# A change to a kernel

A Trainium2 kernel in raw Bass. Each change is traced through the code before it is run; then its result is given, and at the end why.

## The inputs

From the reference program:

~~~python
kernel_name = 'mk_flamingo_gated_d1_seqx_r8_4a287d'
~~~

The reference program's inputs, by name, type and shape:

~~~text
x: float32 [8, 128, 256]
ctx_2048: float32 [8, 128, 256]
g_xattn: float32 [1]
g_ffn: float32 [1]
L0_xattn_ssm_kernel: float32 [16, 256]
L0_xattn_D: float32 [16]
L0_ffn_gating_w: float32 [256, 8]
L0_ffn_w1: float32 [8, 256, 1024]
L0_ffn_b1: float32 [8, 1024]
L0_ffn_w2: float32 [8, 1024, 256]
L0_ffn_b2: float32 [8, 256]
~~~

## The kernel

This version passes the check below. Parts that the changes do not touch are left out, as marked.

~~~python
from contextlib import ExitStack
import concourse.bass as bass
from concourse import mybir
F32 = mybir.dt.float32
F32R = mybir.dt.float32r
F16 = mybir.dt.float16
BF16 = mybir.dt.bfloat16
I32 = mybir.dt.int32
U32 = mybir.dt.uint32
ALU = mybir.AluOpType
ACT = mybir.ActivationFunctionType
AX_X = mybir.AxisListType.X
P = 128
HEAD_DIM = 8
TOP_K = 2
LN_EPS = 1e-5
NORM_EPS = 1e-8
OUT_OF_BOUNDS = 8192.0
def wait_for(engine, semaphore, value):
    if not isinstance(value, int) or value > 0:
        engine.wait_ge(semaphore, value)
def build_gated_block(nc, x, ctx, g_xattn, g_ffn, ssm_kernel, D_skip, gating_w, w1, b1, w2, b2, out):
    B, S, DM = x.shape
    H, L = ssm_kernel.shape
    E, _, HID = w1.shape
    HALVES = DM // P
    T = B * S
    CAP = -(-T * TOP_K * 5 // (E * 4))
    SLOTS = E * CAP
    TILES = SLOTS // P
    PAIRS = E // 2
    TPP = TILES // PAIRS
    CH = HID // P
    KVW = B * HEAD_DIM * HEAD_DIM
    HEAD_RING = 4
    KV_RING = 4
    SKEW = 2
    PROD_RING = 8
    SUM_LAG = 2
    HB = HEAD_DIM // 2
    HEAD_LOOPS = H // HEAD_RING
    GB = B // 2
    ENDS = 4
    EB = B // ENDS
    assert S == P and H * HEAD_DIM == P and L == DM and HALVES == 2 and KVW == 512
    assert 2 * CAP == TPP * P and TPP == 5 and CH == 8
    ROW = P + L
    skewed = nc.dram_tensor("skewed_kernels", (H, P * (ROW + 1)), F32, kind="Internal").ap()
    tokens_dram = nc.dram_tensor("tokens_dram", (T, DM), F32, kind="Internal").ap()
    picks_dram = nc.dram_tensor("picks_dram", (TOP_K * T, DM), F32, kind="Internal").ap()
    with ExitStack() as stack:
        def sb(name, shape, dt=F32):
            return stack.enter_context(nc.sbuf_tensor(name, shape, dt))
        def ps(name, shape, dt=F32):
            return stack.enter_context(nc.psum_tensor(name, shape, dt))
        def sem(name):
            return stack.enter_context(nc.semaphore(name))
        x_sb = sb("x_sb", [P, B, DM])
        ctx_sb = sb("ctx_sb", [P, B, DM])
        xn_sb = sb("xn_sb", [P, B, DM])
        ctxT = sb("ctxT", [P, HALVES, B, P])
        qT = sb("qT", [P, HALVES, B, P])
        attnT = sb("attnT", [P, HALVES, B, P])
# ... lines 64 to 68 left out
        ident = sb("ident", [P, P])
# ... lines 70 to 83 left out
        NR = TOP_K * B
        POOL_HOTS = 4
# ... lines 86 to 89 left out
        before = sb("before", [P, P], BF16)
# ... lines 91 to 97 left out
        onehot = sb("onehot", [P, B, TOP_K, E])
        taken = sb("taken", [P, B, E], BF16)
        before_me = sb("before_me", [P, B, TOP_K, E])
        position = sb("position", [P, B, TOP_K])
        dropped = sb("dropped", [P, B, TOP_K])
        slot = sb("slot", [P, B, TOP_K])
        slot_i = sb("slot_i", [P, B, TOP_K], I32)
        slot_tile_i = sb("slot_tile_i", [P, B, TOP_K], I32)
        slot_col_i = sb("slot_col_i", [P, B, TOP_K], I32)
        slot_col = sb("slot_col", [P, B, TOP_K])
        weight = sb("weight", [P, B, TOP_K])
        tile_hot = sb("tile_hot", [P, NR, TILES])
        tile_ids = sb("tile_ids", [P, NR, TILES], F16)
        col_hot = sb("col_hot", [P, NR, P], F16)
        table_a = sb("table_a", [P, TILES])
        table_b = sb("table_b", [P, TILES])
        table_c = sb("table_c", [P, TILES])
        source_row = sb("source_row", [P, TILES], U32)
        target_row = sb("target_row", [P, TILES], U32)
        w_raw = [[sb(f"w{m}_raw{a}", [P, HALVES * HID]) for m in (1, 2)] for a in range(2)]
        w_hi = [[sb(f"w{m}_hi{a}", [P, HALVES * HID], F32R) for m in (1, 2)] for a in range(2)]
        w_lo = [[sb(f"w{m}_lo{a}", [P, HALVES * HID], F32R) for m in (1, 2)] for a in range(2)]
        def in_columns(t, width, n):
            return [t[:, i * width:(i + 1) * width] for i in range(n)]
        kv = [t.rearrange("p (k c) -> p k c", k=HALVES)
# ... lines 123 to 131 left out
        HR = 4
        hid_hi = [sb(f"hid_hi{i}", [P, CAP], F32R) for i in range(HR)]
        hid_lo = [sb(f"hid_lo{i}", [P, CAP], F32R) for i in range(HR)]
        outT = qT[:].rearrange("p k b c -> p (k b c)")[:, 0:HALVES * 2 * CAP].rearrange("p (k s) -> p k s", k=HALVES)
        rows = kv_space[:, 0:TPP * DM].rearrange("p (t d) -> p t d", t=TPP)
        zeros = sb("zeros", [P, DM])
        picks = [ctx_sb[:], attnT[:].rearrange("p k b c -> p (k b c)").rearrange("p (b d) -> p b d", b=B)]
        bank = [ps(f"bank{i}", [P, 512]) for i in range(8)]
        conv_bank = bank[0:4]
        turn_bank = [bank[4], bank[5], bank[2], bank[3]]
        x2_bank = [bank[6], bank[7], bank[4], bank[5]]
        gate_bank = bank[0]
        pos_bank = bank[1]
# ... lines 145 to 148 left out
        def by_pair(t):
            return t.rearrange("p (b j i) -> p b j i", b=B, j=HEAD_DIM)
        def queries(h, half):
            return qT[:, half, :, bass.ds(HEAD_DIM * h, HEAD_DIM)].unsqueeze(2).broadcast_to(
                [P, B, HEAD_DIM, HEAD_DIM])
        QUADS = [(slice(None), slice(None), slice(0, HB), slice(0, HEAD_DIM)),
                 (slice(None), slice(None), slice(HB, HEAD_DIM), slice(HB, HEAD_DIM))]
        POOL_ITEM = 3
        POOL_LAG = 2
# ... lines 158 to 202 left out
        rows_known = sem("rows_known")
# ... lines 204 to 214 left out
        hid_hi_ready = sem("hid_hi_ready")
        hid_lo_ready = sem("hid_lo_ready")
        outT_ready = sem("outT_ready")
        out_turned = sem("out_turned")
        row_ready = sem("row_ready")
        scattered = sem("scattered")
        zeroed = sem("zeroed")
        picks_zeroed = sem("picks_zeroed")
        picks_loaded = [sem(f"picks_loaded{q}") for q in range(ENDS)]
        first_added = sem("first_added")
        result_ready = sem("result_ready")
        stored = sem("stored")
        in_bank = [turn_in, back_bank]
        def row_bank(t, alone):
            return turn_in if alone and t % 2 else back_bank
        INPUTS_AT = (2, 6)
        SPLITS_AT = 2
        PIECES = 4
        PW = HALVES * HID // PIECES
        def w1_block(t, k, c):
            return t[:, k * HID + c * P:k * HID + (c + 1) * P]
        def w2_block(t, c, m):
            return t[:, c * DM + m * P:c * DM + (m + 1) * P]
        block = stack.enter_context(nc.Block())
        @block.sync
        def _(sp):
            sp.dma_start(kern_sb[:, P:P + L], ssm_kernel).then_inc(kern_loaded, 16)
            sp.dma_start(D_sb[:], D_skip.rearrange("(h a) -> h a", a=1)).then_inc(kern_loaded, 16)
            for q in range(2):
                part = slice(q * GB, (q + 1) * GB)
                sp.dma_start(x_sb[:, part, :], x[part].rearrange("b s d -> s b d")).then_inc(x_loaded[q], 16)
            for q in range(2):
                part = slice(q * GB, (q + 1) * GB)
                sp.dma_start(ctx_sb[:, part, :], ctx[part].rearrange("b s d -> s b d")).then_inc(ctx_loaded[q], 16)
            sp.wait_ge(kern_padded, 1)
            def skew(n):
                heads = slice(SKEW * n, SKEW * (n + 1))
                dst = bass.AP(skewed.tensor, SKEW * n * P * (ROW + 1),
                              [[P * (ROW + 1), SKEW], [ROW + 1, P], [1, ROW]])
                sp.dma_start(dst, kern_sb[heads, :].unsqueeze(1).broadcast_to([SKEW, P, ROW])
                             ).then_inc(kern_in_dram[n], 16)
            def load_toeplitz(j, ring):
                for i in range(HEAD_RING):
                    if isinstance(j, int) and i % SKEW == 0:
                        sp.wait_ge(kern_in_dram[(HEAD_RING * j + i) // SKEW], 16)
                    if ring:
                        sp.wait_ge(kv_used, HEAD_RING * (j - 1) + i + 1)
                    src = skewed[bass.ds(HEAD_RING * j + i, 1), 0:P * ROW].rearrange("a (m l) -> (a m) l", m=P)
                    sp.dma_start(toep[i][:], src[:, P:P + L]).then_inc(toep_loaded[i], 16)
            skew(0)
            skew(1)
# ... lines 266 to 278 left out
            def load_weights(g, a):
                n = 2 * g + a
                sp.dma_start(w_raw[a][0][:].rearrange("p (k h) -> p k h", k=HALVES),
                             w1[bass.ds(n, 1)].rearrange("e (k p) h -> p (e k) h", p=P)
                             ).then_inc(w_loaded[a][0], 16)
                sp.dma_start(w_raw[a][1][:].rearrange("p (c d) -> p c d", c=CH),
                             w2[bass.ds(n, 1)].rearrange("e (c p) d -> p (e c) d", p=P)
                             ).then_inc(w_loaded[a][1], 16)
            for n in range(4, H // SKEW):
                sp.wait_ge(kern_in_dram[n], 16)
            with sp.Fori(2, HEAD_LOOPS) as j:
                load_toeplitz(j, True)
            load_weights(0, 0)
            sp.wait_ge(zeroed, 1)
            for k in range(TOP_K):
                sp.dma_start(picks_dram[k * T:(k + 1) * T].rearrange("(b s) d -> s b d", s=S),
                             zeros[:].unsqueeze(1).broadcast_to([P, B, DM])
                             ).then_inc(picks_zeroed, 16)
            for q in range(2):
                part = slice(q * GB, (q + 1) * GB)
                sp.wait_ge(xn_ready[q], GB)
                sp.dma_start(tokens_dram.rearrange("(b s) d -> s b d", s=S)[:, part, :], xn_sb[:, part, :]
                             ).then_inc(xn_stored, 16)
            sp.wait_ge(summed, HALVES * H)
            load_weights(0, 1)
            with sp.Fori(1, PAIRS) as g:
                for a in range(2):
                    sp.wait_ge(w1_lo_ready, PIECES * (2 * g + a - 1))
                    sp.wait_ge(w2_lo_ready, PIECES * (2 * g + a - 1))
                    load_weights(g, a)
            sp.wait_ge(scattered, 16 * TILES)
            for q in range(ENDS):
                part = slice(q * EB, (q + 1) * EB)
                for k in range(TOP_K):
                    src = picks_dram[k * T:(k + 1) * T].rearrange("(b s) d -> s b d", s=S)
                    sp.dma_start(picks[k][:, part, :], src[:, part, :]).then_inc(picks_loaded[q], 16)
            for q in range(ENDS):
                part = slice(q * EB, (q + 1) * EB)
                sp.wait_ge(result_ready, EB * (q + 1))
                sp.dma_start(out[part].rearrange("b s d -> s b d"), xn_sb[:, part, :]).then_inc(stored, 16)
            sp.wait_ge(stored, 16 * ENDS)
        @block.gpsimd
        def _(pool):
            nc.gpsimd.memset(ident[:], 0.0).then_inc(pool_step, 1)
            nc.gpsimd.memset(ones[:], 1.0).then_inc(pool_step, 1)
            pool.wait_ge(pool_step, 2)
            nc.gpsimd.affine_select(out=ident[:], in_=ident[:], pattern=[[-1, P]], compare_op=ALU.not_equal,
                                    fill=1.0, base=0, channel_multiplier=1).then_inc(consts_made, 1)
            nc.gpsimd.affine_select(out=before[:], in_=ones[:], pattern=[[1, P]], compare_op=ALU.is_gt,
                                    fill=0.0, base=0, channel_multiplier=-1).then_inc(consts_made, 1)
            nc.gpsimd.iota(expert_iota[:], [[1, E]], base=0, channel_multiplier=0,
                           allow_small_or_imprecise_dtypes=True).then_inc(consts_made, 1)
            nc.gpsimd.iota(tile_iota[:], [[1, TILES]], base=0, channel_multiplier=0,
                           allow_small_or_imprecise_dtypes=True).then_inc(consts_made, 1)
            nc.gpsimd.iota(col_iota[:], [[1, P]], base=0, channel_multiplier=0,
                           allow_small_or_imprecise_dtypes=True).then_inc(consts_made, 1)
            nc.gpsimd.iota(item_id[:], [[S, B], [T, TOP_K]], base=1, channel_multiplier=1,
                           allow_small_or_imprecise_dtypes=True).then_inc(consts_made, 1)
            nc.gpsimd.memset(minus_half[:], -0.5).then_inc(pool_step, 1)
            nc.gpsimd.memset(ones_f, 1.0).then_inc(consts_made, 1)
            nc.gpsimd.memset(zeros[:], 0.0).then_inc(zeroed, 1)
            def make_kv(j, first):
                for i in range(HEAD_RING):
                    h = HEAD_RING * j + i
                    if not first or i >= KV_RING:
                        pool.wait_ge(kv_used, h - KV_RING + 1)
                    for half in range(HALVES):
                        if first and i == 0:
                            pool.wait_ge(turn_out, 2 * (half + 1))
                        c = ctxT[:, half, :, bass.ds(HEAD_DIM * h, HEAD_DIM)]
                        quads = by_pair(kv[i % KV_RING][:, half, :])
# ... lines 350 to 357 left out
                        if half == 0 and HALVES * (i - POOL_LAG) + 1 == POOL_ITEM:
                            k = POOL_ITEM % PROD_RING
                            pool.wait_ge(conv_kept, HALVES * (h - POOL_LAG + 1))
                            nc.gpsimd.tensor_tensor(by_pair(prod[k]), by_pair(prod[k]), queries(h - POOL_LAG, 1),
                                                    ALU.mult).then_inc(pool_multiplied, 1)
            def inverse_deviation(count):
                pool.wait_ge(variance_ready, count)
                group = slice(GB * ((count - 1) % 2), GB * ((count - 1) % 2 + 1))
                nc.gpsimd.tensor_tensor(rstd[:, group], rstd[:, group], minus_half[:, group], ALU.pow
                                        ).then_inc(rstd_ready, 1)
            pool.wait_ge(pool_step, 3)
            inverse_deviation(1)
            inverse_deviation(2)
# ... lines 371 to 373 left out
            def w2_piece(n, a, q):
                pool.wait_ge(w_hi_ready, 2 * PIECES * n + PIECES + q + 1)
                cols = slice(q * PW, (q + 1) * PW)
                nc.gpsimd.tensor_tensor(w_lo[a][1][:, cols], w_raw[a][1][:, cols],
                                        w_hi[a][1][:, cols].bitcast(F32), ALU.subtract).then_inc(w2_lo_ready, 1)
            last_token = nc.gpsimd.to_reg(T - 1)
            last_pick = nc.gpsimd.to_reg(TOP_K * T - 1)
            def gather(g, tiles):
                for t in tiles:
                    nc.gpsimd.indirect_dma_start(
                        gathered[:, t, :], None, tokens_dram,
                        bass.IndirectOffsetOnAxis(ap=source_row[:, TPP * g + t:TPP * g + t + 1], axis=0),
                        bounds_check=last_token, oob_is_err=False).then_inc(gather_a if t < 3 else gather_b, 16)
            def scatter(g, t):
                pool.wait_ge(row_ready, TPP * g + t + 1)
                nc.gpsimd.indirect_dma_start(
                    picks_dram, bass.IndirectOffsetOnAxis(ap=target_row[:, TPP * g + t:TPP * g + t + 1], axis=0),
                    rows[:, t, :], None,
                    bounds_check=last_pick, oob_is_err=False).then_inc(scattered, 16)
            for q in range(2):
                inverse_deviation(3 + q)
                pool.wait_ge(rstd_ready, 3 + q)
                part = slice(q * GB, (q + 1) * GB)
                nc.gpsimd.tensor_tensor(shift[:, part], neg_mean[:, part], rstd[:, part], ALU.mult
                                        ).then_inc(shift_ready, 1)
            for q in range(PIECES):
                w2_piece(0, 0, q)
            pool.wait_ge(slot_col_ready, 1)
            for r in range(NR - POOL_HOTS, NR):
                nc.gpsimd.tensor_scalar(col_hot[:, r, :], col_iota[:], slot_col[:, r // TOP_K, r % TOP_K:r % TOP_K + 1], None,
                                        ALU.is_equal).then_inc(pool_hots, 1)
            pool.wait_ge(xn_stored, 16 * 2)
            pool.wait_ge(rows_known, 2)
            gather(0, range(TPP))
            pool.wait_ge(picks_zeroed, 16 * TOP_K)
            for g in range(PAIRS):
                for q in range(PIECES):
                    if g > 0 and q < TPP - 2:
                        scatter(g - 1, 2 + q)
                    w2_piece(2 * g + 1, 1, q)
                if g < PAIRS - 1:
                    pool.wait_ge(in_turned, HALVES * (2 * g + 2))
                    gather(g + 1, range(TPP))
                for q in range(PIECES):
                    if q < 2:
                        scatter(g, q)
                    if g < PAIRS - 1:
                        w2_piece(2 * g + 2, 0, q)
            for t in range(2, TPP):
                scatter(PAIRS - 1, t)
        @block.tensor
        def _(pe):
            def turn(use, src, half, b0):
                wait_for(pe, turn_out, use - 3)
                for q in range(4):
                    b = b0 + q
                    last = pe.transpose(turn_bank[use % 4][:, q * P:(q + 1) * P],
                                        src[:, b, half * P:(half + 1) * P], ident[:])
                last.then_inc(turned, 1)
            def place_x(q):
                pe.wait_ge(x_loaded[q], 16)
                for b in range(q * GB, (q + 1) * GB):
                    pe.matmul(x2_bank[b // 2][:, (b % 2) * DM:(b % 2 + 1) * DM], ident[:], x_sb[:, b, :],
                              start=(b % 2 == 0), stop=False, skip_group_check=True)
# ... lines 438 to 451 left out
            NB = E * (CH + HALVES)
            pe.wait_ge(turn_out, 5)
            pe.transpose(turn_bank[0][:, 0:NB], bias_rows[:], ident[0:NB, 0:NB]).then_inc(turned, 1)
            pe.wait_ge(turn_out, 6)
            pe.wait_ge(consts_made, 7)
# ... lines 457 to 460 left out
            def convolve(j, first):
                for i in range(HEAD_RING):
# ... lines 463 to 478 left out
                    last.then_inc(kv_used, 1)
            def gate_queries(batches):
                for b in batches:
                    for half in range(HALVES):
                        last = pe.matmul(turn_bank[1][:, b * E:(b + 1) * E], qT[:, half, b, :], gate_sb[:, half, :],
                                         start=False, stop=(half == 1), skip_group_check=True)
                last.then_inc(queries_gated, 1)
# ... lines 486 to 526 left out
            def inputs(g, a, half):
                if half == 0:
                    pe.wait_ge(gather_a, 16 * 3 * (g + 1))
                    if a == 1:
                        pe.wait_ge(gather_b, 16 * 2 * (g + 1))
                wait_for(pe, in_lo_ready, HALVES * (2 * g + a))
                if half == 1:
                    wait_for(pe, row_ready, TPP * g - 3)
                if a == 0:
                    pieces = [(0, 0, P, 0), (1, 0, P, P), (2, 0, P // 2, 2 * P)]
                else:
                    pieces = [(3, 0, P, P // 2), (4, 0, P, P // 2 + P), (2, P // 2, P, 0)]
                for t, p0, p1, col in pieces:
                    last = pe.transpose(in_bank[half][:, col:col + p1 - p0],
                                        gathered[p0:p1, t, half * P:(half + 1) * P], ident[p0:p1, p0:p1])
                last.then_inc(in_turned, 1)
# ... lines 543 to 555 left out
            def down(n, a, c):
                if c == 0:
                    pe.wait_ge(w_hi_ready, 2 * PIECES * (n + 1))
                    pe.wait_ge(w2_lo_ready, PIECES * (n + 1))
                    wait_for(pe, outT_ready, n - 1)
                pe.wait_ge(hid_lo_ready, CH * n + c + 1)
                for m in range(HALVES):
                    hi, lo = w2_block(w_hi[a][1], c, m), w2_block(w_lo[a][1], c, m)
                    bankm = down_bank[a][m][:, 0:CAP]
                    pe.matmul(bankm, hi, hid_hi[c % HR][:], start=(c == 0), stop=False)
                    pe.matmul(bankm, hi, hid_lo[c % HR][:], start=False, stop=False)
                    last = pe.matmul(bankm, lo, hid_hi[c % HR][:], start=False, stop=(c == CH - 1))
                last.then_inc(down_done, 1)
            def back(g, t, alone=False):
                if t == 0:
                    pe.wait_ge(outT_ready, 2 * g + 1)
                if t == 2:
                    pe.wait_ge(outT_ready, 2 * g + 2)
                if t == 2 and not alone:
                    pe.wait_ge(in_lo_ready, HALVES * (2 * g + 4))
                wait_for(pe, row_ready, TPP * g + t - (1 if alone else 0))
                for half in range(HALVES):
                    last = pe.transpose(row_bank(t, alone)[:, half * P:(half + 1) * P],
                                        outT[:, half, t * P:(t + 1) * P], ident[:])
                last.then_inc(out_turned, 1)
            def pair(g, first, last):
                for a in range(2):
                    n = 2 * g + a
                    for c in range(CH):
                        up(n, a, c)
                        if c >= 2:
                            down(n, a, c - 2)
                        elif a == 1 or not first:
                            down(n - 1, 1 - a, c + CH - 2)
                        if a == 0 and not first and 3 <= c < 6:
                            back(g - 1, c - 1)
                        if a == 1 and 3 <= c < 5:
                            back(g, c - 3)
                        if c == INPUTS_AT[a] and not (last and a == 1):
                            for half in range(HALVES):
                                inputs(g + a, 1 - a, half)
            pe.wait_ge(rows_known, 2)
            pe.wait_ge(x2_kept, B // 2)
            inputs(0, 0, 0)
            inputs(0, 0, 1)
            pair(0, True, False)
            with pe.Fori(1, PAIRS - 1) as g:
                pair(g, False, False)
            pair(PAIRS - 1, False, True)
            down(E - 1, 1, CH - 2)
            down(E - 1, 1, CH - 1)
# ... lines 607 to 609 left out
        def _(act):
# ... lines 611 to 619 left out
            act.wait_ge(tanh_ready, 1)
            nc.scalar.activation(scaled_ident, ident[:], ACT.Identity, scale=tanh2[:, 0:1]).then_inc(gate_scaled, 1)
            act.wait_ge(gate_centered, 1)
            nc.scalar.activation(scaled_gate[:], gate_c[:], ACT.Identity, scale=tanh2[:, 0:1]
                                 ).then_inc(gate_scaled, 1)
            def keep(j, first):
                for k in range(HALVES * HEAD_RING):
                    h = HEAD_RING * j + k // HALVES
                    act.wait_ge(kv_used if k % HALVES else conv_ready, h + 1)
                    if not first or k >= PROD_RING:
                        act.wait_ge(summed, HALVES * HEAD_RING * j + k - PROD_RING + 1)
                    y, kept = by_pair(conv_bank[k % 4][:]), by_pair(prod[k % PROD_RING])
                    nc.scalar.copy(kept[:, :, 0:HB, :], y[:, :, 0:HB, :])
                    nc.scalar.copy(kept[:, :, HB:, :], y[:, :, :, HB:].rearrange("p b i j -> p b j i")
                                   ).then_inc(conv_kept, 1)
# ... lines 635 to 637 left out
            def split(g, a, piece):
                m, q = piece // PIECES, piece % PIECES
                n = 2 * g + a
                if q == 0:
                    act.wait_ge(w_loaded[a][m], 16 * (g + 1))
                    if m == 0:
                        wait_for(act, up_done, CH * (n - 1))
                    else:
                        wait_for(act, down_done, CH * (n - 1))
                cols = slice(q * PW, (q + 1) * PW)
                nc.scalar.copy(w_hi[a][m][:, cols], w_raw[a][m][:, cols]).then_inc(w_hi_ready, 1)
            def input_high(g, a, half):
                n2 = 2 * (2 * g + a) + half
                act.wait_ge(in_turned, n2 + 1)
                if half == 0:
                    wait_for(act, up_done, CH * (2 * g + a - 1))
                nc.scalar.copy(in_hi[a][:, half, :], in_bank[half][:, 0:CAP]).then_inc(in_hi_ready, 1)
            def hidden(n, c):
                act.wait_ge(up_done, CH * n + c + 1)
                wait_for(act, hid_lo_ready, CH * n + c - 1)
                nc.scalar.activation(hid[c % 2][:], up_bank[c % 2][:, 0:CAP], ACT.Relu,
                                     bias=biasT[:, bass.ds(CH * n + c, 1)]).then_inc(hid_ready, 1)
            def output(n, a, g):
                act.wait_ge(down_done, CH * (n + 1))
                wait_for(act, out_turned, TPP * g)
                for m in range(HALVES):
                    last = nc.scalar.activation(outT[:, m, a * CAP:(a + 1) * CAP], down_bank[a][m][:, 0:CAP],
                                                ACT.Identity, bias=biasT[:, bass.ds(E * CH + HALVES * n + m, 1)])
                last.then_inc(outT_ready, 1)
            for piece in range(2 * PIECES):
                split(0, 0, piece)
            def normalize(q):
                act.wait_ge(shift_ready, q + 1)
                for b in range(q * GB, (q + 1) * GB):
                    nc.scalar.activation(xn_sb[:, b, :], x2_bank[b // 2][:, (b % 2) * DM:(b % 2 + 1) * DM],
                                         ACT.Identity, bias=shift[:, b:b + 1], scale=rstd[:, b:b + 1]
                                         ).then_inc(xn_ready[q], 1)
# ... lines 675 to 684 left out
            def pair(g, first, last):
                for a in range(2):
                    n = 2 * g + a
                    for c in range(CH):
                        hidden(n, c)
                        if c == 1 and (a == 1 or not first):
                            output(n - 1, 1 - a, g if a == 1 else g - 1)
                        if c >= 1 and not (last and a == 1):
                            g2, a2 = (g, 1) if a == 0 else (g + 1, 0)
                            if c == INPUTS_AT[a]:
                                for half in range(HALVES):
                                    input_high(g2, a2, half)
                            if 0 <= c - SPLITS_AT < PIECES:
                                split(g2, a2, 2 * (c - SPLITS_AT))
                                split(g2, a2, 2 * (c - SPLITS_AT) + 1)
# ... lines 700 to 705 left out
        def _(dve):
            steps = [0]
            def step(ins):
                steps[0] += 1
                ins.then_inc(dve_step, 1)
                dve.wait_ge(dve_step, steps[0])
# ... lines 712 to 715 left out
            def of_batch(source, b):
                if source is x_sb:
                    return x_sb[:, b, :]
                return source[b // 2][:, (b % 2) * DM:(b % 2 + 1) * DM]
            def statistics(group, source):
# ... lines 721 to 730 left out
                nc.vector.tensor_scalar(rstd[:, cols], moments[:, cols, 1], LN_EPS, None, ALU.add
                                        ).then_inc(variance_ready, 1)
            def normalize(group, count, ready):
                dve.wait_ge(rstd_ready, count)
                for b in group:
                    nc.vector.tensor_scalar(xn_sb[:, b, :], x_sb[:, b, :], moments[:, b, 0:1], rstd[:, b:b + 1],
                                            ALU.subtract, ALU.mult).then_inc(ready, 1)
            groups = [range(q * GB, (q + 1) * GB) for q in range(2)]
            for q in range(2):
# ... lines 740 to 745 left out
            nc.vector.scalar_tensor_tensor(
                out=gate_c[:], in0=turn_bank[1][:, B * E:(B + 1) * E].unsqueeze(1).broadcast_to([P, HALVES, E]),
                scalar=-1.0 / DM, in1=gate_sb[:], op0=ALU.mult, op1=ALU.add).then_inc(gate_centered, 1)
            ITEMS = HALVES * HEAD_RING
            def multiply(j, k):
                h, half = HEAD_RING * j + k // HALVES, k % HALVES
                dve.wait_ge(conv_kept, ITEMS * j + k + 1)
                p = by_pair(prod[k % PROD_RING])
                nc.vector.tensor_tensor(p, p, queries(h, half), ALU.mult).then_inc(multiplied, 1)
            def add_up(j, k):
                h, half = HEAD_RING * j + k // HALVES, k % HALVES
                if k == POOL_ITEM:
                    dve.wait_ge(pool_multiplied, j + 1)
                else:
                    dve.wait_ge(multiplied, (ITEMS - 1) * j + k + (1 if k < POOL_ITEM else 0))
                nc.vector.tensor_reduce(attnT[:, half, :, bass.ds(HEAD_DIM * h, HEAD_DIM)],
                                        by_pair(prod[k % PROD_RING]),
                                        AX_X, ALU.add).then_inc(summed, 1)
            def attend(j, first):
                for k in range(ITEMS):
                    if k != POOL_ITEM:
                        multiply(j, k)
                    if k >= SUM_LAG:
                        add_up(j, k - SUM_LAG)
                    elif not first:
                        add_up(j - 1, ITEMS + k - SUM_LAG)
# ... lines 772 to 785 left out
            def w1_split(g, a, q):
                n = 2 * g + a
                dve.wait_ge(w_hi_ready, 2 * PIECES * n + q + 1)
                cols = slice(q * PW, (q + 1) * PW)
                nc.vector.tensor_tensor(w_lo[a][0][:, cols], w_raw[a][0][:, cols],
                                        w_hi[a][0][:, cols].bitcast(F32), ALU.subtract).then_inc(w1_lo_ready, 1)
            dve.wait_ge(gated, 1)
            dve.wait_ge(old_logits_ready, 1)
# ... lines 794 to 814 left out
            step(nc.vector.tensor_tensor(onehot[:], top8_at[:, :, 0:TOP_K].unsqueeze(3).broadcast_to(bke),
                                         expert_iota[:].unsqueeze(1).unsqueeze(1).broadcast_to(bke), ALU.is_equal))
            nc.vector.tensor_tensor(taken[:], onehot[:, :, 0], onehot[:, :, 1], ALU.add).then_inc(taken_ready, 1)
            dve.wait_ge(positions_ready, 1)
            pos = pos_bank[:, 0:B * E].rearrange("p (b e) -> p b e", b=B)
# ... lines 820 to 831 left out
            nc.vector.tensor_tensor(tile_ids[:], tile_hot[:],
                                    item_id[:].rearrange("p b k -> p (b k)").unsqueeze(2).broadcast_to(bt),
                                    ALU.mult).then_inc(tiles_marked, 1)
            dve.wait_ge(slot_col_ready, 1)
            for r in range(NR - POOL_HOTS):
                nc.vector.tensor_scalar(col_hot[:, r, :], col_iota[:], slot_col[:, r // TOP_K, r % TOP_K:r % TOP_K + 1], None,
                                        ALU.is_equal).then_inc(dve_hots, 1)
            dve.wait_ge(table_ready, 1)
            table = gate_bank[:, 128:128 + TILES]
            nc.vector.tensor_scalar(table_a[:], table, float(T), -float(T), ALU.is_gt, ALU.mult)
            nc.vector.tensor_scalar(table_b[:], table, 1.0, -1.0, ALU.max, ALU.add)
            step(nc.vector.tensor_scalar(table_c[:], table, 0.0, OUT_OF_BOUNDS, ALU.is_equal, ALU.mult))
            nc.vector.tensor_tensor(source_row[:], table_b[:], table_a[:], ALU.add).then_inc(rows_known, 1)
            nc.vector.tensor_tensor(target_row[:], table_c[:], table_b[:], ALU.add).then_inc(rows_known, 1)
            both = top8[:, :, 0:TOP_K]
            step(nc.vector.tensor_reduce(small[:, 3, :], both, AX_X, ALU.add))
            step(nc.vector.tensor_scalar(small[:, 3, :], small[:, 3, :], NORM_EPS, None, ALU.add))
            step(nc.vector.reciprocal(small[:, 3, :], small[:, 3, :]))
            nc.vector.tensor_scalar(dropped[:], position[:], float(CAP), tanh2[:, 1:2], ALU.is_lt, ALU.mult)
            step(nc.vector.tensor_tensor(weight[:], both, small[:, 3, :].unsqueeze(2).broadcast_to([P, B, TOP_K]),
                                         ALU.mult))
            step(nc.vector.tensor_tensor(weight[:], weight[:], dropped[:], ALU.mult))
            for q in range(PIECES):
                w1_split(0, 0, q)
            def input_low(g, a, half):
                n2 = 2 * (2 * g + a) + half
                dve.wait_ge(in_hi_ready, n2 + 1)
                nc.vector.tensor_tensor(in_lo[a][:, half, :], in_bank[half][:, 0:CAP],
                                        in_hi[a][:, half, :].bitcast(F32), ALU.subtract).then_inc(in_lo_ready, 1)
            def hidden_split(n, c):
                dve.wait_ge(hid_ready, CH * n + c + 1)
                wait_for(dve, down_done, CH * n + c - HR + 1)
                nc.vector.tensor_copy(hid_hi[c % HR][:], hid[c % 2][:]).then_inc(hid_hi_ready, 1)
                dve.wait_ge(hid_hi_ready, CH * n + c + 1)
                nc.vector.tensor_tensor(hid_lo[c % HR][:], hid[c % 2][:], hid_hi[c % HR][:].bitcast(F32),
                                        ALU.subtract).then_inc(hid_lo_ready, 1)
            def row_tile(g, t, alone=False):
                dve.wait_ge(out_turned, TPP * g + t + 1)
                if t == 0:
                    wait_for(dve, scattered, 16 * TPP * g)
                nc.vector.tensor_copy(rows[:, t, :], row_bank(t, alone)[:, 0:DM]).then_inc(row_ready, 1)
            input_low(0, 0, 0)
            input_low(0, 0, 1)
            def pair(g, first, last):
                for a in range(2):
                    n = 2 * g + a
                    for c in range(CH):
                        hidden_split(n, c)
                        if a == 0 and not first and 3 <= c < 6:
                            row_tile(g - 1, c - 1)
                        if a == 1 and 3 <= c < 5:
                            row_tile(g, c - 3)
                        if c >= 1 and not (last and a == 1):
                            g2, a2 = (g, 1) if a == 0 else (g + 1, 0)
                            if c == INPUTS_AT[a]:
                                for half in range(HALVES):
                                    input_low(g2, a2, half)
                            if 0 <= c - SPLITS_AT < PIECES:
                                w1_split(g2, a2, c - SPLITS_AT)
            pair(0, True, False)
            with dve.Fori(1, PAIRS - 1) as g:
                pair(g, False, False)
            pair(PAIRS - 1, False, True)
            for t in range(2, TPP):
                row_tile(PAIRS - 1, t, alone=True)
            def first_pick(b):
                nc.vector.scalar_tensor_tensor(out=x_sb[:, b, :], in0=picks[0][:, b, :],
                                               scalar=weight[:, b, 0:1], in1=x_sb[:, b, :],
                                               op0=ALU.mult, op1=ALU.add).then_inc(first_added, 1)
            def second_pick(b):
                dve.wait_ge(first_added, b + 1)
                nc.vector.scalar_tensor_tensor(out=xn_sb[:, b, :], in0=picks[1][:, b, :],
                                               scalar=weight[:, b, 1:2], in1=x_sb[:, b, :],
                                               op0=ALU.mult, op1=ALU.add).then_inc(result_ready, 1)
            dve.wait_ge(x2_kept, B // 2)
            for q in range(ENDS):
                dve.wait_ge(picks_loaded[q], 16 * TOP_K)
                for b in range(q * EB, (q + 1) * EB):
                    first_pick(b)
                for b in range(q * EB, (q + 1) * EB):
                    second_pick(b)
_INS = ['x', 'ctx_2048', 'g_xattn', 'g_ffn', 'L0_xattn_ssm_kernel', 'L0_xattn_D', 'L0_ffn_gating_w',
        'L0_ffn_w1', 'L0_ffn_b1', 'L0_ffn_w2', 'L0_ffn_b2']
def kernel(**inputs):
    import numpy as np
    import concourse.bacc as bacc
    from concourse.bass_utils import run_bass_kernel_spmd
    nc = bacc.Bacc("TRN2", target_bir_lowering=False, num_devices=1)
    arrays, args = {}, []
    for name in _INS:
        a = np.ascontiguousarray(inputs[name])
        arrays[f"in_{name}"] = a
        args.append(nc.dram_tensor(f"in_{name}", a.shape, mybir.dt.from_np(a.dtype), kind="ExternalInput").ap())
    out = nc.dram_tensor("out", arrays["in_x"].shape, F32, kind="ExternalOutput").ap()
    build_gated_block(nc, *args, out)
    result = run_bass_kernel_spmd(nc, [arrays], core_ids=[0])
    return result.results[0]["out"]
~~~

## The check

Each version is built for the chip and then run in the instruction-level simulator with its race detector on. The run must end, and the outputs must be finite and agree with the reference within bounds. A version can fail by a data race, a semaphore race, a deadlock, NaN or inf, wrong values, a read of memory that it has not written, or a refusal by the build. The simulator fills memory that was never written with NaN and refuses most reads of bytes that still belong to an earlier tile.

## Change 1, to the kernel above

~~~diff
--- before.py
+++ after.py
@@ -47,7 +47,9 @@
     ROW = P + L
     skewed = nc.dram_tensor("skewed_kernels", (H, P * (ROW + 1)), F32, kind="Internal").ap()
     tokens_dram = nc.dram_tensor("tokens_dram", (T, DM), F32, kind="Internal").ap()
-    picks_dram = nc.dram_tensor("picks_dram", (TOP_K * T, DM), F32, kind="Internal").ap()
+    PLANES = TOP_K + 1
+    EARLY = TPP * (PAIRS - 1) + 3
+    picks_dram = nc.dram_tensor("picks_dram", (PLANES * T, DM), F32, kind="Internal").ap()
     with ExitStack() as stack:
         def sb(name, shape, dt=F32):
             return stack.enter_context(nc.sbuf_tensor(name, shape, dt))
@@ -106,6 +108,8 @@
         slot_col_i = sb("slot_col_i", [P, B, TOP_K], I32)
         slot_col = sb("slot_col", [P, B, TOP_K])
         weight = sb("weight", [P, B, TOP_K])
+        last_parts = sb("last_parts", [P, B, TOP_K])
+        last_weight = sb("last_weight", [P, B])
         tile_hot = sb("tile_hot", [P, NR, TILES])
         tile_ids = sb("tile_ids", [P, NR, TILES], F16)
         col_hot = sb("col_hot", [P, NR, P], F16)
@@ -113,6 +117,7 @@
         table_b = sb("table_b", [P, TILES])
         table_c = sb("table_c", [P, TILES])
         source_row = sb("source_row", [P, TILES], U32)
+        half_targets = sb("half_targets", [P, 1], U32)
         target_row = sb("target_row", [P, TILES], U32)
         w_raw = [[sb(f"w{m}_raw{a}", [P, HALVES * HID]) for m in (1, 2)] for a in range(2)]
         w_hi = [[sb(f"w{m}_hi{a}", [P, HALVES * HID], F32R) for m in (1, 2)] for a in range(2)]
@@ -135,7 +140,8 @@
         outT = qT[:].rearrange("p k b c -> p (k b c)")[:, 0:HALVES * 2 * CAP].rearrange("p (k s) -> p k s", k=HALVES)
         rows = kv_space[:, 0:TPP * DM].rearrange("p (t d) -> p t d", t=TPP)
         zeros = sb("zeros", [P, DM])
-        picks = [ctx_sb[:], attnT[:].rearrange("p k b c -> p (k b c)").rearrange("p (b d) -> p b d", b=B)]
+        picks = [ctx_sb[:]] + [t[:].rearrange("p k b c -> p (k b c)").rearrange("p (b d) -> p b d", b=B)
+                               for t in (attnT, ctxT)]
         bank = [ps(f"bank{i}", [P, 512]) for i in range(8)]
         conv_bank = bank[0:4]
         turn_bank = [bank[4], bank[5], bank[2], bank[3]]
@@ -218,10 +224,13 @@
         out_turned = sem("out_turned")
         row_ready = sem("row_ready")
         scattered = sem("scattered")
+        last_scattered = sem("last_scattered")
         zeroed = sem("zeroed")
         picks_zeroed = sem("picks_zeroed")
         picks_loaded = [sem(f"picks_loaded{q}") for q in range(ENDS)]
+        last_loaded = [sem(f"last_loaded{q}") for q in range(ENDS)]
         first_added = sem("first_added")
+        second_added = sem("second_added")
         result_ready = sem("result_ready")
         stored = sem("stored")
         in_bank = [turn_in, back_bank]
@@ -229,6 +238,7 @@
             return turn_in if alone and t % 2 else back_bank
         INPUTS_AT = (2, 6)
         SPLITS_AT = 2
+        BACK_AT = 3
         PIECES = 4
         PW = HALVES * HID // PIECES
         def w1_block(t, k, c):
@@ -290,7 +300,7 @@
                 load_toeplitz(j, True)
             load_weights(0, 0)
             sp.wait_ge(zeroed, 1)
-            for k in range(TOP_K):
+            for k in range(PLANES):
                 sp.dma_start(picks_dram[k * T:(k + 1) * T].rearrange("(b s) d -> s b d", s=S),
                              zeros[:].unsqueeze(1).broadcast_to([P, B, DM])
                              ).then_inc(picks_zeroed, 16)
@@ -306,12 +316,17 @@
                     sp.wait_ge(w1_lo_ready, PIECES * (2 * g + a - 1))
                     sp.wait_ge(w2_lo_ready, PIECES * (2 * g + a - 1))
                     load_weights(g, a)
-            sp.wait_ge(scattered, 16 * TILES)
+            def load_picks(k, q, semaphore):
+                part = slice(q * EB, (q + 1) * EB)
+                src = picks_dram[k * T:(k + 1) * T].rearrange("(b s) d -> s b d", s=S)
+                sp.dma_start(picks[k][:, part, :], src[:, part, :]).then_inc(semaphore, 16)
+            sp.wait_ge(scattered, 16 * EARLY)
             for q in range(ENDS):
-                part = slice(q * EB, (q + 1) * EB)
                 for k in range(TOP_K):
-                    src = picks_dram[k * T:(k + 1) * T].rearrange("(b s) d -> s b d", s=S)
-                    sp.dma_start(picks[k][:, part, :], src[:, part, :]).then_inc(picks_loaded[q], 16)
+                    load_picks(k, q, picks_loaded[q])
+            sp.wait_ge(last_scattered, 16 * (TILES + 1 - EARLY))
+            for q in range(ENDS):
+                load_picks(TOP_K, q, last_loaded[q])
             for q in range(ENDS):
                 part = slice(q * EB, (q + 1) * EB)
                 sp.wait_ge(result_ready, EB * (q + 1))
@@ -377,19 +392,20 @@
                 nc.gpsimd.tensor_tensor(w_lo[a][1][:, cols], w_raw[a][1][:, cols],
                                         w_hi[a][1][:, cols].bitcast(F32), ALU.subtract).then_inc(w2_lo_ready, 1)
             last_token = nc.gpsimd.to_reg(T - 1)
-            last_pick = nc.gpsimd.to_reg(TOP_K * T - 1)
+            last_pick = nc.gpsimd.to_reg(PLANES * T - 1)
             def gather(g, tiles):
                 for t in tiles:
                     nc.gpsimd.indirect_dma_start(
                         gathered[:, t, :], None, tokens_dram,
                         bass.IndirectOffsetOnAxis(ap=source_row[:, TPP * g + t:TPP * g + t + 1], axis=0),
                         bounds_check=last_token, oob_is_err=False).then_inc(gather_a if t < 3 else gather_b, 16)
-            def scatter(g, t):
-                pool.wait_ge(row_ready, TPP * g + t + 1)
+            def scatter(g, t, slots=P, targets=None, count=None, done=scattered):
+                pool.wait_ge(row_ready, count or TPP * g + t + 1)
+                if targets is None:
+                    targets = target_row[0:slots, TPP * g + t:TPP * g + t + 1]
                 nc.gpsimd.indirect_dma_start(
-                    picks_dram, bass.IndirectOffsetOnAxis(ap=target_row[:, TPP * g + t:TPP * g + t + 1], axis=0),
-                    rows[:, t, :], None,
-                    bounds_check=last_pick, oob_is_err=False).then_inc(scattered, 16)
+                    picks_dram, bass.IndirectOffsetOnAxis(ap=targets, axis=0), rows[0:slots, t, :], None,
+                    bounds_check=last_pick, oob_is_err=False).then_inc(done, 16)
             for q in range(2):
                 inverse_deviation(3 + q)
                 pool.wait_ge(rstd_ready, 3 + q)
@@ -403,9 +419,10 @@
                 nc.gpsimd.tensor_scalar(col_hot[:, r, :], col_iota[:], slot_col[:, r // TOP_K, r % TOP_K:r % TOP_K + 1], None,
                                         ALU.is_equal).then_inc(pool_hots, 1)
             pool.wait_ge(xn_stored, 16 * 2)
-            pool.wait_ge(rows_known, 2)
+            pool.wait_ge(rows_known, 1)
             gather(0, range(TPP))
-            pool.wait_ge(picks_zeroed, 16 * TOP_K)
+            pool.wait_ge(rows_known, 4)
+            pool.wait_ge(picks_zeroed, 16 * PLANES)
             for g in range(PAIRS):
                 for q in range(PIECES):
                     if g > 0 and q < TPP - 2:
@@ -419,8 +436,10 @@
                         scatter(g, q)
                     if g < PAIRS - 1:
                         w2_piece(2 * g + 2, 0, q)
-            for t in range(2, TPP):
-                scatter(PAIRS - 1, t)
+            scatter(PAIRS - 1, 2, slots=P // 2)
+            scatter(PAIRS - 1, 2, targets=half_targets[:], count=EARLY + 1, done=last_scattered)
+            for t in range(3, TPP):
+                scatter(PAIRS - 1, t, count=EARLY + t - 1, done=last_scattered)
         @block.tensor
         def _(pe):
             def turn(use, src, half, b0):
@@ -566,17 +585,17 @@
                     pe.matmul(bankm, hi, hid_lo[c % HR][:], start=False, stop=False)
                     last = pe.matmul(bankm, lo, hid_hi[c % HR][:], start=False, stop=(c == CH - 1))
                 last.then_inc(down_done, 1)
-            def back(g, t, alone=False):
+            def back(g, t, alone=False, cols=P):
                 if t == 0:
                     pe.wait_ge(outT_ready, 2 * g + 1)
-                if t == 2:
+                if t == 2 and cols == P:
                     pe.wait_ge(outT_ready, 2 * g + 2)
-                if t == 2 and not alone:
+                if t == 2 and not alone and cols == P:
                     pe.wait_ge(in_lo_ready, HALVES * (2 * g + 4))
-                wait_for(pe, row_ready, TPP * g + t - (1 if alone else 0))
+                wait_for(pe, row_ready, TPP * g + (max(t, 3) if alone else t))
                 for half in range(HALVES):
-                    last = pe.transpose(row_bank(t, alone)[:, half * P:(half + 1) * P],
-                                        outT[:, half, t * P:(t + 1) * P], ident[:])
+                    last = pe.transpose(row_bank(t, alone)[0:cols, half * P:(half + 1) * P],
+                                        outT[:, half, t * P:t * P + cols], ident[:])
                 last.then_inc(out_turned, 1)
             def pair(g, first, last):
                 for a in range(2):
@@ -589,12 +608,14 @@
                             down(n - 1, 1 - a, c + CH - 2)
                         if a == 0 and not first and 3 <= c < 6:
                             back(g - 1, c - 1)
-                        if a == 1 and 3 <= c < 5:
-                            back(g, c - 3)
+                        if a == 1 and BACK_AT <= c < BACK_AT + 2:
+                            back(g, c - BACK_AT)
+                        if a == 1 and last and c == BACK_AT + 2:
+                            back(g, 2, cols=P // 2)
                         if c == INPUTS_AT[a] and not (last and a == 1):
                             for half in range(HALVES):
                                 inputs(g + a, 1 - a, half)
-            pe.wait_ge(rows_known, 2)
+            pe.wait_ge(rows_known, 4)
             pe.wait_ge(x2_kept, B // 2)
             inputs(0, 0, 0)
             inputs(0, 0, 1)
@@ -842,7 +863,18 @@
             nc.vector.tensor_scalar(table_b[:], table, 1.0, -1.0, ALU.max, ALU.add)
             step(nc.vector.tensor_scalar(table_c[:], table, 0.0, OUT_OF_BOUNDS, ALU.is_equal, ALU.mult))
             nc.vector.tensor_tensor(source_row[:], table_b[:], table_a[:], ALU.add).then_inc(rows_known, 1)
+            dve.wait_ge(rows_known, 1)
+            for part, cols in ((slice(P // 2, P), slice(TILES - 3, TILES - 2)), (slice(0, P), slice(TILES - 2, TILES))):
+                last = nc.vector.scalar_tensor_tensor(
+                    out=table_b[part, cols], in0=table_a[part, cols], scalar=float(TOP_K * T),
+                    in1=table_b[part, cols], op0=ALU.add, op1=ALU.add)
+            step(last)
             nc.vector.tensor_tensor(target_row[:], table_c[:], table_b[:], ALU.add).then_inc(rows_known, 1)
+            low, high, middle = slice(0, P // 2), slice(P // 2, P), slice(TILES - 3, TILES - 2)
+            nc.vector.tensor_scalar(half_targets[low, :], table[low, middle], 0.0, OUT_OF_BOUNDS, ALU.mult, ALU.add
+                                    ).then_inc(rows_known, 1)
+            nc.vector.tensor_tensor(half_targets[high, :], table_c[high, middle], table_b[high, middle], ALU.add
+                                    ).then_inc(rows_known, 1)
             both = top8[:, :, 0:TOP_K]
             step(nc.vector.tensor_reduce(small[:, 3, :], both, AX_X, ALU.add))
             step(nc.vector.tensor_scalar(small[:, 3, :], small[:, 3, :], NORM_EPS, None, ALU.add))
@@ -851,6 +883,8 @@
             step(nc.vector.tensor_tensor(weight[:], both, small[:, 3, :].unsqueeze(2).broadcast_to([P, B, TOP_K]),
                                          ALU.mult))
             step(nc.vector.tensor_tensor(weight[:], weight[:], dropped[:], ALU.mult))
+            step(nc.vector.tensor_tensor(last_parts[:], weight[:], onehot[:, :, :, E - 1], ALU.mult))
+            nc.vector.tensor_tensor(last_weight[:], last_parts[:, :, 0], last_parts[:, :, 1], ALU.add)
             for q in range(PIECES):
                 w1_split(0, 0, q)
             def input_low(g, a, half):
@@ -865,11 +899,11 @@
                 dve.wait_ge(hid_hi_ready, CH * n + c + 1)
                 nc.vector.tensor_tensor(hid_lo[c % HR][:], hid[c % 2][:], hid_hi[c % HR][:].bitcast(F32),
                                         ALU.subtract).then_inc(hid_lo_ready, 1)
-            def row_tile(g, t, alone=False):
-                dve.wait_ge(out_turned, TPP * g + t + 1)
+            def row_tile(g, t, part=slice(0, P), alone=False):
+                dve.wait_ge(out_turned, TPP * g + t + (2 if alone else 1))
                 if t == 0:
                     wait_for(dve, scattered, 16 * TPP * g)
-                nc.vector.tensor_copy(rows[:, t, :], row_bank(t, alone)[:, 0:DM]).then_inc(row_ready, 1)
+                nc.vector.tensor_copy(rows[part, t, :], row_bank(t, alone)[part, 0:DM]).then_inc(row_ready, 1)
             input_low(0, 0, 0)
             input_low(0, 0, 1)
             def pair(g, first, last):
@@ -879,8 +913,10 @@
                         hidden_split(n, c)
                         if a == 0 and not first and 3 <= c < 6:
                             row_tile(g - 1, c - 1)
-                        if a == 1 and 3 <= c < 5:
-                            row_tile(g, c - 3)
+                        if a == 1 and BACK_AT <= c < BACK_AT + 2:
+                            row_tile(g, c - BACK_AT)
+                        if a == 1 and last and c == BACK_AT + 2:
+                            row_tile(g, 2, slice(0, P // 2))
                         if c >= 1 and not (last and a == 1):
                             g2, a2 = (g, 1) if a == 0 else (g + 1, 0)
                             if c == INPUTS_AT[a]:
@@ -892,24 +928,26 @@
             with dve.Fori(1, PAIRS - 1) as g:
                 pair(g, False, False)
             pair(PAIRS - 1, False, True)
-            for t in range(2, TPP):
+            row_tile(PAIRS - 1, 2, slice(P // 2, P), alone=True)
+            for t in range(3, TPP):
                 row_tile(PAIRS - 1, t, alone=True)
-            def first_pick(b):
-                nc.vector.scalar_tensor_tensor(out=x_sb[:, b, :], in0=picks[0][:, b, :],
-                                               scalar=weight[:, b, 0:1], in1=x_sb[:, b, :],
-                                               op0=ALU.mult, op1=ALU.add).then_inc(first_added, 1)
-            def second_pick(b):
-                dve.wait_ge(first_added, b + 1)
-                nc.vector.scalar_tensor_tensor(out=xn_sb[:, b, :], in0=picks[1][:, b, :],
-                                               scalar=weight[:, b, 1:2], in1=x_sb[:, b, :],
-                                               op0=ALU.mult, op1=ALU.add).then_inc(result_ready, 1)
+            def add_pick(k, b, scale, result, done):
+                nc.vector.scalar_tensor_tensor(out=result[:, b, :], in0=picks[k][:, b, :], scalar=scale,
+                                               in1=x_sb[:, b, :], op0=ALU.mult, op1=ALU.add).then_inc(done, 1)
             dve.wait_ge(x2_kept, B // 2)
             for q in range(ENDS):
+                batches = range(q * EB, (q + 1) * EB)
                 dve.wait_ge(picks_loaded[q], 16 * TOP_K)
+                for b in batches:
+                    add_pick(0, b, weight[:, b, 0:1], x_sb, first_added)
+                for b in batches:
+                    dve.wait_ge(first_added, b + 1)
+                    add_pick(1, b, weight[:, b, 1:2], x_sb, second_added)
+            for q in range(ENDS):
+                dve.wait_ge(last_loaded[q], 16)
                 for b in range(q * EB, (q + 1) * EB):
-                    first_pick(b)
-                for b in range(q * EB, (q + 1) * EB):
-                    second_pick(b)
+                    dve.wait_ge(second_added, b + 1)
+                    add_pick(TOP_K, b, last_weight[:, b:b + 1], xn_sb, result_ready)
 _INS = ['x', 'ctx_2048', 'g_xattn', 'g_ffn', 'L0_xattn_ssm_kernel', 'L0_xattn_D', 'L0_ffn_gating_w',
         'L0_ffn_w1', 'L0_ffn_b1', 'L0_ffn_w2', 'L0_ffn_b2']
 def kernel(**inputs):
~~~

### Trace

1. Hunks in diff order.
- `PLANES`, `EARLY`, and `picks_dram` at `PLANES * T` rows.
- New SBUF tensors `last_parts`, `last_weight`, `half_targets`; `picks[2]` is a view of `ctxT`.
- New semaphores `last_scattered`, `last_loaded`, `second_added`; constant `BACK_AT`.
- SP: zeroes three planes, loads planes 0 and 1 early and plane 2 late.
- Pool: `last_pick`, the `scatter` arguments, `rows_known` waits of 1 and 4, a new tail.
- PE: `back` with `cols`, a half tile in the last pair, `rows_known` 4.
- DVE: adjusts `table_b`, writes `half_targets` and `last_weight`, changes `row_tile`, and adds in three stages.

2. Sizes. `KVW == 512` gives B = 8, so T = 1024. `2 * CAP == 640` gives CAP = 320 and E = 8. TILES = 20, PAIRS = 4, TPP = 5, EARLY = 18, PLANES = 3, EB = 2. The last expert owns slots 2240..2559. Since 2240 = 17*128 + 64, that is tile 17 partitions 64..127 and tiles 18 and 19. The slices `TILES - 3` with `P // 2` upward, and `TILES - 2` to `TILES`, match.

3. Are the target rows right? `item_id` runs 1..2048. `table_b` is id-1, and `table_a` is -1024 for the second choice. For last-expert slots, `(table_a + 2048) + table_b` = token + 2048, within 2048..3071; `last_pick` is 3071. An empty slot gets 8192 or 10240, both out of bounds and skipped. `half_targets[low]` is table*0 + 8192, also skipped. A token's two choices are different experts, so plane 2 rows are unique within a scatter and across scatters.

4. DVE order around the tables. `source_row` reads `table_b`; `dve.wait_ge(rows_known, 1)` stands before the in-place `scalar_tensor_tensor`, so that overwrite is ordered. The two updates touch different columns, 17 and 18..19. `step(last)` waits on the second only; is the first covered? The PSUM page gives the VectorE queue as strict FIFO, and the Trainium skill's VectorE page says one intervening DVE op removes the stale read; here an op and a semaphore wait both stand between. Inputs of each instruction start in the same quadrant (64 or 0), so the two-quadrant hang does not apply.

5. `half_targets[low]` is a new read of PSUM bank 0 after `rows_known` 1. Can PE write that bank meanwhile? PE now has `pe.wait_ge(rows_known, 4)` before `inputs(0, 0, 0)`, and the four increments, all on DVE, come after that read. One PSUM tensor input is legal, and the output is a 4-byte U32 in SBUF. Pool starts its gather at 1, when `source_row` is complete, and waits for 4 before any scatter. No gap.

6. Counts for the last pair (g = 3), starting from 15 in `out_turned` and `row_ready`.
- Tiles 0 and 1 at c = 3, 4 give 16 and 17.
- The half tile at c = 5: PE waits `row_ready` 17, `out_turned` becomes 18; `row_tile(3, 2, slice(0, 64))` waits 15+2+1 = 18; `row_ready` becomes 18.
- The upper half waits `out_turned` 15+2+2 = 19; tiles 3 and 4 wait 20 and 21.
- Pool waits 18 for the first half, then EARLY+1 = 19, then EARLY+2 = 20, then 21. These agree.

7. The PE calls after the final `down` (lines 607 to 609) are left out. The printed `row_tile` tail takes tiles 2..4 with `alone=True`. A non-alone tile 2 would wait for `in_lo_ready` 20, yet only 16 increments exist, so the unseen calls must be alone. Then t = 2 waits `row_ready` 18: the half tile has left `back_bank`. t = 3 uses `turn_in` and waits 18; its last `input_low` reader lies earlier in DVE order. t = 4 returns to `back_bank` and waits 19, after the upper half is copied. All bank reuse is ordered.

8. Is the half transpose reading finished data? `outT[:, half, 256:320]` lies wholly in expert 6's 0..319. `back` at t = 0 waited for `outT_ready` 7, and PE runs in program order. ACT's later output writes 320..639, which is disjoint. Shapes: input [128, 64], identity 128x128, output [0:64, 128]. Legal.

9. Could PE and DVE lock at c = 5? PE waits for `row_ready` 17. DVE reaches that `row_tile` after `hidden_split(7, 4)`, which needs `up` 4 and `down_done` 57 (`down(7, 0)`, issued at c = 2). Both were issued by PE earlier. DVE then needs `out_turned` 17, issued at c = 4. No cycle. The Pool tail waits only on these copies.

10. `rows` reuse: `row_tile(3, 0)` waits `scattered` 240, all 15 earlier scatters, and no later scatter can have been issued by then. The half scatter reads `rows[0:64, 2]` while DVE writes `rows[64:128, 2]`: disjoint partitions. The second tile-2 scatter also reads the low half, already written.

11. Final sums. `scattered` reaches 16*18 with 15+2+1 scatters; `last_scattered` needs 16*3 and receives three. Each of SP's two waits is for the full sum, so the DMA page's warning about shared completion semaphores does not bite on them. Planes 0 and 1 are then read while three scatters still write. Do they overlap? By step 3, those land only in rows 2048 upward, and the early loads read 0..2047. The destination operand names all of `picks_dram`, so disjointness rests on index values. The printed scatters of neighbouring tiles already run unordered into that same operand, separated only by their indices.

12. Arithmetic and aliases. Plane 0 or 1 for a last-expert pick stays zero, and `last_weight` picks the same weight through `onehot[:, :, :, E - 1]`. Plane 2 is zero-filled and awaited with `picks_zeroed` 48 before any scatter. `x_sb` updates are chained by `first_added` and `second_added` at b+1, and `result_ready` counts 8. `last_weight` has no increment, but many later DVE semaphore waits follow it. `ctxT` is 2*8*128 = 2048 words, as `picks` needs, and is loaded after every scatter. `ctx_sb` and `attnT` are now loaded during expert 7's tail; the aliases in lines 123 to 131 are left out, and the printed tail uses `qT`, `kv_space` and separate `hid_hi`/`hid_lo` tensors. New SBUF is about 100 bytes.

13. Weighing. No printed count, bank reuse or operand fails. The riskiest new access is the early read of planes 0 and 1 beside the last scatters, closed by `scalar=float(TOP_K * T)` together with the 8192 in `half_targets`. The remaining doubt is an unseen alias and how the detector sees indirect writes. The forecast is a pass.

Verdict before the run: it passes the check (chance of passing: 81 in 100).

### Result

The version passed the check.

## Why change 1 passed

A near version failed with a semaphore race:

~~~text
SemaphoreRace: Pool (I-549) increments semaphore 178:scattered from 288 to 304 and is not ordered after SP (I-198)'s wait for it >= 288, which can be met by Pool (I-543) (incremented it to 256), Pool (I-545) (incremented it to 272), Pool (I-547) (incremented it to 288) and also by Pool (I-545) (incremented it to 272), Pool (I-547) (incremented it to 288) and this update: on hardware the wait may pass after either.
~~~

From that version to this one:

~~~diff
--- before.py
+++ after.py
@@ -225,4 +225,5 @@
         row_ready = sem("row_ready")
         scattered = sem("scattered")
+        last_scattered = sem("last_scattered")
         zeroed = sem("zeroed")
         picks_zeroed = sem("picks_zeroed")
@@ -324,5 +325,5 @@
                 for k in range(TOP_K):
                     load_picks(k, q, picks_loaded[q])
-            sp.wait_ge(scattered, 16 * (TILES + 1))
+            sp.wait_ge(last_scattered, 16 * (TILES + 1 - EARLY))
             for q in range(ENDS):
                 load_picks(TOP_K, q, last_loaded[q])
@@ -399,5 +400,5 @@
                         bass.IndirectOffsetOnAxis(ap=source_row[:, TPP * g + t:TPP * g + t + 1], axis=0),
                         bounds_check=last_token, oob_is_err=False).then_inc(gather_a if t < 3 else gather_b, 16)
-            def scatter(g, t, slots=P, targets=None, count=None):
+            def scatter(g, t, slots=P, targets=None, count=None, done=scattered):
                 pool.wait_ge(row_ready, count or TPP * g + t + 1)
                 if targets is None:
@@ -405,5 +406,5 @@
                 nc.gpsimd.indirect_dma_start(
                     picks_dram, bass.IndirectOffsetOnAxis(ap=targets, axis=0), rows[0:slots, t, :], None,
-                    bounds_check=last_pick, oob_is_err=False).then_inc(scattered, 16)
+                    bounds_check=last_pick, oob_is_err=False).then_inc(done, 16)
             for q in range(2):
                 inverse_deviation(3 + q)
@@ -437,7 +438,7 @@
                         w2_piece(2 * g + 2, 0, q)
             scatter(PAIRS - 1, 2, slots=P // 2)
-            scatter(PAIRS - 1, 2, targets=half_targets[:], count=EARLY + 1)
+            scatter(PAIRS - 1, 2, targets=half_targets[:], count=EARLY + 1, done=last_scattered)
             for t in range(3, TPP):
-                scatter(PAIRS - 1, t, count=EARLY + t - 1)
+                scatter(PAIRS - 1, t, count=EARLY + t - 1, done=last_scattered)
         @block.tensor
         def _(pe):
~~~

The place most easily broken is the early load of planes 0 and 1. SP passes `sp.wait_ge(scattered, 16 * EARLY)`, that is 288, while three more scatters may still be in flight. Two things keep it right.

First, the semaphore. `done=last_scattered` sends the last three increments elsewhere, so exactly 18 scatters, 15+2+1, feed `scattered`. A value of 288 can then only mean that all 18 have landed. `last_scattered` gets three increments and SP waits for all 48.

The near version kept one semaphore and waited for `16 * (TILES + 1)` later. Its message says the wait for 288 could be met by I-543, I-545, I-547, or by I-545, I-547 and I-549. A later scatter's 16 could stand in for an earlier scatter not yet landed. The DMA page states the same: DMAs sharing a semaphore can fill a count before the earlier one has landed. The rule thus comes from the message and from a skill page; on a chip, stale picks would be possible (not run).

Second, the data. `scalar=float(TOP_K * T)` moves the last expert's rows to 2048 and above, and `half_targets[low]` is 8192, out of bounds. The late scatters therefore miss the rows being loaded.

The trace in hindsight. The forecast was right. Step 11 decided it: 288 equals the full sum of `scattered`, and 48 that of `last_scattered`; steps 3 and 4 carry the row disjointness.

Step 3 is right that "An empty slot gets 8192 or 10240": in the changed columns `table_a` is 0 for an empty slot, so `table_b` becomes 2048 and the target is 10240, while the other columns give 8192. Step 5 says "the four increments, all on DVE, come after that read", but those of `source_row` and `target_row` come before it, and the third is the read's own. Its conclusion stands, because a wait for 4 includes that third increment.

Step 7 rested on the left-out PE tail, and step 12 on unseen aliases. The pass settles both for the checker, along with the doubt over indirect writes.

To carry over. When a wait is moved to a partial count of a DMA semaphore, check that each later DMA's increment of that same semaphore is ordered after the wait or after the increments that the wait counts; otherwise the late ones need a semaphore of their own.
